# Convolution, sorted-edge graph attention and an expert layer over image nodes

A Trainium2 kernel in raw Bass, and a series of changes to it. Each change is traced through the code, then its result is given.

SP moves whole tensors by DMA, pool issues the indirect gathers and scatters, PE does the matmuls, ACT the exponentials and DVE most of the arithmetic. DVE turns the sorted edge keys into one row of destinations per partition, and `pairs` counts the 64-column pairs of chunks that the widest row needs. The edge loop then runs two 32-column chunks per trip over double buffers (`gathered`, `headrow`, `state`), with scans that carry a running maximum, a weight sum and weighted features from `state[last]` into `state[u]`. SP writes each finished chunk to `state_d`, pool later gathers one row per node from it into `last_rows`, and a carry joins nodes that cross partitions. Named semaphores order all of this, between engines and between dependent DVE instructions.

## The inputs

The reference program's inputs, by name, type and shape:

~~~text
x: float32 [32, 64, 16, 16]
L0_conv_weight: float32 [64, 1, 3, 3]
L0_conv_bias: float32 [64]
L0_conv_scl_in: float32 [64]
L0_conv_srarh_shift: float32 [64]
L0_conv_pad_fill = 0.0
L0_ffn_W_gat: float32 [64, 16]
L0_ffn_att_src: float32 [4, 4]
L0_ffn_att_dst: float32 [4, 4]
L0_ffn_b_gat: float32 [16]
L0_ffn_ln_gamma: float32 [16]
L0_ffn_ln_beta: float32 [16]
L0_ffn_W1: float32 [4, 64, 128]
L0_ffn_b1: float32 [4, 128]
L0_ffn_W2: float32 [4, 128, 64]
L0_ffn_b2: float32 [4, 64]
L0_ffn_edge_index: int32 [2, 262144]
~~~

## The kernel

This version passes the check below. Parts that the changes do not touch are left out, as marked.

~~~python
import concourse.bass as bass
from concourse import mybir
from contextlib import ExitStack
F32 = mybir.dt.float32
I32 = mybir.dt.int32
ALU = mybir.AluOpType
ACT = mybir.ActivationFunctionType
AX = mybir.AxisListType
P = 128
B, C, S = 32, 64, 256
SIDE = 16
NODES = B * S
EDGES = 262144
COLS = EDGES // P
TILES = NODES // P
HALF = B // 2
TOK = HALF * S
CH = 512
NCH = TOK // CH
PAIRS = TOK // P
HEADS, EXP = 4, 4
HE = HEADS * EXP
HID = 2 * C
SRC_BITS = 13
KEY_ONE = 0x20000000
ROW = HE + HEADS
ST = HEADS + HEADS + HE
TC = 32
PAIRW = 2 * TC
NPAIR = COLS // PAIRW
BLK = 64
NBLK = COLS // BLK
NSAMP = NBLK - 1
SROW = NSAMP + 2
GROUP = 8
NGROUP = TILES // GROUP + 1
DROPPED = 9000.0
KEY_END = 2.0 ** -55
BIG = 1.0e30
MAGIC = 12582912.0
FAR = 1 << 20
LN1_EPS, LN2_EPS, LN3_EPS = 1e-6, 1e-5, 1e-5
SLOPE = 0.2
LOG_COLS = 11
LOG_EDGES = 18
def build(nc, A, out):
    ctx = ExitStack()
    with ctx:
        def sb(name, shape, dt=F32):
            return ctx.enter_context(nc.sbuf_tensor(name, shape, dt))
        def sem(name):
            return ctx.enter_context(nc.semaphore(name))
        def dram(name, shape, dt=F32):
            return nc.dram_tensor(name, shape, dt).ap()
# ... lines 55 to 70 left out
        SP_ = SIDE + 2
# ... lines 72 to 74 left out
        LEVELS_T = list(range(LOG_COLS + 1, LOG_EDGES + 1))
        PASSES = 2 * len(LEVELS_T)
# ... lines 77 to 82 left out
        SORTED = at
# ... lines 84 to 165 left out
        psum = [ctx.enter_context(nc.psum_tensor(f"ps{n}", [P, 512], F32)) for n in range(8)]
# ... lines 167 to 183 left out
        CHN = HEADS * (1 + EXP)
        cx = sb("cx", [P, 4, CHN])
        ct = found_flat[0:CHN, 0:12 * P].rearrange("p (a b) -> p a b", a=12)
        cback = sb("cback", [P, ST])
        names = ("edges_in x_in conv_in chan_in pad_in gat_in rows_in w1_in b1_in w2_in b2_in consts pool made "
                 "taps_made dve signs_ready keys_out keys_moved banks_moved ln1_centred ln1_squared ln1_var "
# ... lines 190 to 193 left out
                 "block_ready found_in dfirst_in places_ready first_ready ends_ps idx_ready "
                 "zeros_ready zeros_out heads_out neutral_ready neutral_out gath0 gath1 head_in0 head_in1 "
                 "diffs_ready weights_ready state_ready state_out0 state_out1 "
                 "carry_x carry_t carry_diff carry_w carry_c carry_b carry_row carry_out carry_in carry_idx last_in "
                 "hid_ps hid_ready ex_ps ex_ready node_diff node_w node_var node_std top_ready top_exp "
# ... lines 199 to 202 left out
        def _(sp):
# ... lines 204 to 210 left out
            for h in range(2):
                rows = slice(h * C, (h + 1) * C)
                sp.dma_start(w3[rows, :], A["weight"].rearrange("c a i j -> c (a i j)")).then_inc(s["conv_in"], 16)
                for n, name in enumerate(("bias", "scl_in", "srarh_shift")):
                    sp.dma_start(chan[rows, n:n + 1], A[name].rearrange("(c a) -> c a", a=1)).then_inc(s["chan_in"], 16)
            sp.dma_start(pad_i[:, :], A["pad"].bitcast(I32).rearrange("(a n) -> a n", a=1).broadcast_to([P, 2])) \
              .then_inc(s["pad_in"], 16)
            sp.wait_ge(s["consts"], 1)
            for h in range(2):
                rows = slice(h * C, (h + 1) * C)
                sp.dma_start(wgat[rows, h, :], A["W_gat"]).then_inc(s["gat_in"], 16)
                sp.dma_start(w1[rows, h, :, :], A["W1"].rearrange("e c n -> c e n")).then_inc(s["w1_in"], 16)
            for n, name in enumerate(("att_src", "att_dst")):
                sp.dma_start(rowc[:, n, :], A[name].rearrange("(a h) e -> a (h e)", a=1).broadcast_to([P, HE])) \
                  .then_inc(s["rows_in"], 16)
            for n, name in enumerate(("b_gat", "ln_gamma", "ln_beta")):
                sp.dma_start(rowc[:, 2 + n, :], A[name].rearrange("(a n) -> a n", a=1).broadcast_to([P, HE])) \
                  .then_inc(s["rows_in"], 16)
            with nc.allow_non_contiguous_dma(reason="small weights"):
                sp.dma_start(b1[:, :], A["b1"].rearrange("e n -> n e")).then_inc(s["b1_in"], 16)
            sp.dma_start(w2[:, :, :], A["W2"].rearrange("e n c -> n e c")).then_inc(s["w2_in"], 16)
            sp.dma_start(b2[:, :], A["b2"].rearrange("(a e) c -> a (e c)", a=1)).then_inc(s["b2_in"], 16)
            sp.wait_ge(s["zeros_ready"], 1)
            for rows, n in ((heads_d, HEADS), (state_d, ST)):
                sp.dma_start(rows.rearrange("(p t) h -> p (t h)", p=P).rearrange("p (a t) -> p a t", a=n),
                             zeros[:, :].rearrange("p (a t) -> p a t", a=1).broadcast_to([P, n, COLS])) \
                  .then_inc(s["zeros_out"], 16)
            sp.wait_ge(s["neutral_ready"], 1)
            sp.dma_start(carry_d.rearrange("(p t) s -> p (t s)", p=P), neutral).then_inc(s["neutral_out"], 16)
            sp.wait_ge(s["table_ready"], 1)
            sp.dma_start(rows_d.rearrange("(t p) r -> p t r", p=P), table[:, :, :]).then_inc(s["rows_out"], 16)
            sp.dma_start(adst_d.rearrange("(t p) r -> p t r", p=P), adst[:, :, :]).then_inc(s["adst_out"], 16)
            sp.wait_ge(s["sorted_ready"], 1)
            sp.dma_start(keys_d, keys[SORTED][:, :].bitcast(I32)).then_inc(s["keysort_out"], 16)
            sp.wait_ge(s["dests_ready"], 1)
            sp.dma_start(dests_d, dests).then_inc(s["dests_out"], 16)
            sp.wait_ge(s["pairs_ready"], 1)
            pairs = sp.value_load(pairs_i[0:1, 0:1], min_val=1, max_val=NPAIR)
            sp.wait_ge(s["heads_out"], 16 * TILES)
            heads_v = heads_d.rearrange("(p t) h -> p t h", p=P)
            state_v = state_d.rearrange("(p t) s -> p t s", p=P)
            for u in range(2):
                sp.dma_start(headrow[u][:, :, :], heads_v[:, u * TC:(u + 1) * TC, :]).then_inc(s[f"head_in{u}"], 16)
            with sp.Fori(0, NPAIR - 1) as i:
                with sp.If(i + 1 < pairs):
                    for u in range(2):
                        sp.wait_ge(s["state_ready"], i * 2 + (u + 1))
                        sp.dma_start(state_v[:, bass.ds(i * PAIRW + u * TC, TC), :], state[u][:, :, :]) \
                          .then_inc(s[f"state_out{u}"], 16)
                        sp.dma_start(headrow[u][:, :, :], heads_v[:, bass.ds(i * PAIRW + (u * TC + PAIRW), TC), :]) \
                          .then_inc(s[f"head_in{u}"], 16)
                with sp.Else():
                    pass
            sp.wait_ge(s["edges_done"], 1)
            for u in range(2):
                sp.dma_start(state_v[:, bass.ds(pairs * PAIRW + (u * TC - PAIRW), TC), :], state[u][:, :, :]) \
                  .then_inc(s[f"state_out{u}"], 16)
            for u in range(2):
                sp.wait_ge(s[f"state_out{u}"], pairs * 16)
            sp.sem_inc(s["states_out"], 1)
            sp.wait_ge(s["carry_out"], 16)
            sp.dma_start(carried, carry_d.rearrange("(t p) s -> p t s", p=P)).then_inc(s["carry_in"], 16)
            for c in range(NCH):
                sp.wait_ge(s["final"], c + 1)
                for h in range(2):
# ... lines 276 to 280 left out
        def _(pool):
            steps = [0]
            def settle(ins):
                steps[0] += 1
                ins.then_inc(s["pool"], 1)
                pool.wait_ge(s["pool"], steps[0])
            settle(pool.memset(wgat[:, :, :], 0.0))
            settle(pool.memset(w1, 0.0))
            settle(pool.iota(signs_i[:, 7:8], [[0, 1]], base=0, channel_multiplier=1))
            pool.iota(targets[:, :], [[P, TILES + 1]], base=0, channel_multiplier=1).then_inc(s["consts"], 1)
            pool.wait_ge(s["consts"], 1)
            for tile in (ident, shift1, shift2, blockmean):
# ... lines 293 to 299 left out
            settle(pool.iota(group_i[:, :], [[GROUP * P, NGROUP]], base=0, channel_multiplier=0))
            settle(pool.iota(column, [[1, COLS]], base=0, channel_multiplier=0))
            settle(pool.iota(nodes1k, [[1, GROUP * P]], base=0, channel_multiplier=0))
            settle(pool.memset(blockmean[0:C, 0:C], 1.0 / C))
# ... lines 304 to 315 left out
            settle(pool.memset(neutral, 0.0))
            pool.memset(neutral.rearrange("p (t s) -> p t s", s=ST)[:, :, 0:HEADS], -BIG).then_inc(s["neutral_ready"], 1)
            pool.wait_ge(s["neutral_ready"], 1)
            node_bound, edge_bound, block_bound = (pool.to_reg(n - 1) for n in (NODES, EDGES, P * NBLK))
            def gather_rows(u):
                for t in range(TC):
                    pool.indirect_dma_start(out=gathered[u][:, t, :], out_offset=None, in_=rows_d,
                                            in_offset=bass.IndirectOffsetOnAxis(ap=index[u][:, t:t + 1], axis=0),
                                            bounds_check=node_bound, oob_is_err=False).then_inc(s[f"gath{u}"], 16)
            key_blocks = keys_d.rearrange("p (a b) -> (p a) b", b=BLK)
            pool.wait_ge(s["keysort_out"], 16)
            pool.wait_ge(s["blocks_ready"], 1)
            for j in range(NBLK + 1):
                dst = keys[1 - SORTED][:, j * BLK:(j + 1) * BLK].bitcast(I32) if j < NBLK else prev[:, :]
                pool.indirect_dma_start(out=dst, out_offset=None, in_=key_blocks,
                                        in_offset=bass.IndirectOffsetOnAxis(ap=blocks_i[:, j:j + 1], axis=0),
                                        bounds_check=block_bound, oob_is_err=False).then_inc(s["shared_in"], 16)
            pool.wait_ge(s["rows_out"], 16)
            pool.wait_ge(s["adst_out"], 16)
            pool.wait_ge(s["idx_ready"], 1)
            pool.indirect_dma_start(out=dfirst[:, :], out_offset=None, in_=adst_d,
                                    in_offset=bass.IndirectOffsetOnAxis(ap=dfirst_i[:, :], axis=0),
                                    bounds_check=node_bound, oob_is_err=False).then_inc(s["dfirst_in"], 16)
            gather_rows(0)
            gather_rows(1)
            dest_blocks = dests_d.rearrange("p (a b) -> (p a) b", b=BLK)
            pool.wait_ge(s["dests_out"], 16)
            pool.wait_ge(s["block_ready"], 1)
            pool.wait_ge(s["neutral_out"], 16)
            for t in range(TILES + 1):
                pool.indirect_dma_start(out=found[:, t, :], out_offset=None, in_=dest_blocks,
                                        in_offset=bass.IndirectOffsetOnAxis(ap=block_i[:, t:t + 1], axis=0),
                                        bounds_check=block_bound, oob_is_err=False).then_inc(s["found_in"], 16)
            pool.wait_ge(s["zeros_out"], 32)
            pool.wait_ge(s["places_ready"], 1)
            for t in range(TILES):
                pool.indirect_dma_start(out=heads_d, in_=adst[:, t, :], in_offset=None,
                                        out_offset=bass.IndirectOffsetOnAxis(ap=scat_i[:, 0, t:t + 1], axis=0),
                                        bounds_check=edge_bound, oob_is_err=False).then_inc(s["heads_out"], 16)
            pairs = pool.value_load(pairs_i[0:1, 0:1], min_val=1, max_val=NPAIR)
            with pool.Fori(0, NPAIR - 1) as i:
                with pool.If(i + 1 < pairs):
                    for u in range(2):
                        pool.wait_ge(s["state_ready"], i * 2 + (u + 1))
                        pool.sem_inc(s["refill_begun"], 1)
                        gather_rows(u)
                with pool.Else():
                    pass
            pool.wait_ge(s["neutral_out"], 16)
            pool.wait_ge(s["carry_row"], 1)
            pool.indirect_dma_start(out=carry_d, in_=cback[:, :], in_offset=None,
                                    out_offset=bass.IndirectOffsetOnAxis(ap=cidx_i[:, :], axis=0),
                                    bounds_check=node_bound, oob_is_err=False).then_inc(s["carry_out"], 16)
            pool.wait_ge(s["states_out"], 1)
            for t in range(TILES):
                pool.indirect_dma_start(out=last_rows[:, t, :], out_offset=None, in_=state_d,
                                        in_offset=bass.IndirectOffsetOnAxis(ap=scat_i[:, 1, t:t + 1], axis=0),
                                        bounds_check=edge_bound, oob_is_err=False).then_inc(s["last_in"], 16)
        @block.tensor
        def _(pe):
            T = nc.tensor
            def expert_out(g, e):
                k = g * EXP + e
                pe.wait_ge(s["hid_ready"], k + 1)
                for j in range(4):
                    last = T.matmul(psum[2 + j // 2][:, (j % 2) * EXP * C + e * C:(j % 2) * EXP * C + (e + 1) * C],
                                    hidden[k % 2][:, j * P:(j + 1) * P], w2[:, e, :], start=False,
                                    stop=(e == EXP - 1), skip_group_check=True)
                last.then_inc(s["ex_ps"], 1)
            pe.wait_ge(s["made"], 1)
            pe.wait_ge(s["x_in"], 32)
            with pe.Fori(0, NCH) as i:
                pe.wait_ge(s["ln1_squared"], i)
                T.matmul(ps_centre[:, :], centring[:, :], x_sb[:, bass.ds(i * CH, CH)], start=True, stop=True) \
                    .then_inc(s["ln1_centred"], 1)
                pe.wait_ge(s["ln1_squared"], i + 1)
# ... lines 392 to 396 left out
            def conv(c):
                pe.wait_ge(s["padded_ready"], c + 1)
                if c >= 1:
                    pe.wait_ge(s["x1_ready"], c)
                for k in range(9):
                    last = T.matmul(ps_conv[:, :], taps[:, k, :],
                                    padded[c % 2][:, :, k // 3:k // 3 + SIDE, k % 3:k % 3 + SIDE],
                                    start=(k == 0), stop=(k == 8))
                last.then_inc(s["conv_done"], 1)
# ... lines 406 to 496 left out
        def _(act):
            N = nc.scalar
# ... lines 499 to 542 left out
            act.wait_ge(s["pairs_ready"], 1)
            pairs = act.value_load(pairs_i[0:1, 0:1], min_val=1, max_val=NPAIR)
            with act.Fori(0, NPAIR) as i:
                with act.If(i < pairs):
                    for u in range(2):
                        act.wait_ge(s["diffs_ready"], i * 2 + (u + 1))
                        N.activation(weight, diff, ACT.Exp).then_inc(s["weights_ready"], 1)
                with act.Else():
                    pass
            act.wait_ge(s["carry_diff"], 1)
# ... lines 553 to 560 left out
        def _(dve):
            V = nc.vector
            done = [0]
            def link(ins):
                done[0] += 1
                ins.then_inc(s["dve"], 1)
                dve.wait_ge(s["dve"], done[0])
            V.memset(zeros[:, :], 0.0).then_inc(s["zeros_ready"], 1)
            V.memset(eps[:, 0:1], LN1_EPS)
            V.memset(eps[:, 1:2], LN2_EPS)
            V.memset(eps[:, 2:3], LN3_EPS)
            V.memset(sources[:, COLS:COLS + PAIRW], 0)
            dve.wait_ge(s["consts"], 1)
            for b in range(7):
                ins = V.tensor_scalar(signs_i[:, b:b + 1], signs_i[:, 7:8], b, 1, ALU.logical_shift_right, ALU.bitwise_and)
            link(ins)
            V.tensor_scalar(signs[:, :], signs_i[:, 0:7], -2.0, 1.0, ALU.mult, ALU.add).then_inc(s["signs_ready"], 1)
            dve.wait_ge(s["edges_in"], 32)
            src_i, dst_i = keys[0][:, :].bitcast(I32), keys[1][:, :].bitcast(I32)
            V.tensor_scalar(src_i, src_i, float(NODES - 1), 0.0, ALU.min, ALU.max)
            link(V.tensor_scalar(dst_i, dst_i, float(NODES), 0.0, ALU.min, ALU.max))
            link(V.tensor_scalar(dst_i, dst_i, SRC_BITS, KEY_ONE, ALU.logical_shift_left, ALU.bitwise_or))
            link(V.tensor_tensor(src_i, src_i, dst_i, ALU.bitwise_or))
            link(V.tensor_scalar(keys[0][:, :], keys[0][:, :], signs[:, 0:1], None, ALU.mult))
            dve.wait_ge(s["pad_in"], 16)
            lo, hi = pad_i[:, 0:1], pad_i[:, 1:2]
            pt = [pad_t[:, n:n + 1] for n in range(6)]
            V.tensor_scalar(pt[0], hi, 20, 0x7FF, ALU.logical_shift_right, ALU.bitwise_and)
            V.tensor_scalar(pt[1], hi, 0xFFFFF, 3, ALU.bitwise_and, ALU.logical_shift_left)
            V.tensor_scalar(pt[2], lo, 29, 7, ALU.logical_shift_right, ALU.bitwise_and)
            V.tensor_scalar(pt[3], lo, 28, 1, ALU.logical_shift_right, ALU.bitwise_and)
            link(V.tensor_scalar(pt[4], hi, 31, 31, ALU.logical_shift_right, ALU.logical_shift_left))
            V.tensor_scalar(pad_f[:, 1:2], pt[0], float(1023 - 127), None, ALU.is_gt)
            link(V.tensor_scalar(pt[0], pt[0], -float(1023 - 127), 0.0, ALU.add, ALU.max))
            link(V.tensor_scalar(pt[0], pt[0], 255.0, None, ALU.min))
            link(V.tensor_scalar(pt[0], pt[0], 23, None, ALU.logical_shift_left))
            link(V.tensor_tensor(pt[1], pt[1], pt[2], ALU.bitwise_or))
            link(V.tensor_tensor(pt[1], pt[1], pt[0], ALU.bitwise_or))
            link(V.tensor_tensor(pt[1], pt[1], pt[3], ALU.add))
            link(V.tensor_tensor(pt[1], pt[1], pt[4], ALU.bitwise_or))
            link(V.tensor_tensor(pad_f[:, 0:1], pt[1].bitcast(F32), pad_f[:, 1:2], ALU.mult))
            for n in range(2):
# ... lines 603 to 612 left out
                def end(ins):
                    link(ins) if signal is None else ins.then_inc(s[signal], 1)
# ... lines 615 to 627 left out
            def norm1(c):
                cs = slice(c * CH, (c + 1) * CH)
                dve.wait_ge(s["ln1_std"], NCH)
                if c >= 2:
                    dve.wait_ge(s["conv_done"], c - 1)
                link(V.reciprocal(rstd, std1[:, cs]))
                V.tensor_tensor(padded[c % 2][:, :, 1:1 + SIDE, 1:1 + SIDE],
                                centred[:, cs].rearrange("p (b r c) -> p b r c", b=2, r=SIDE),
                                rstd.rearrange("p (b r c) -> p b r c", b=2, r=SIDE), ALU.mult) \
                 .then_inc(s["padded_ready"], 1)
                dve.wait_ge(s["padded_ready"], c + 1)
            def round_down(dst, scratch, value, scalar, op):
                link(V.tensor_scalar(scratch, value, scalar, MAGIC, op, ALU.add))
                link(V.tensor_scalar(scratch, scratch, MAGIC, None, ALU.subtract))
                link(V.scalar_tensor_tensor(out=dst, in0=value, scalar=scalar, in1=scratch, op0=op, op1=ALU.is_lt))
                link(V.tensor_tensor(dst, scratch, dst, ALU.subtract))
# ... lines 644 to 657 left out
            def norm2(c):
                cs = slice(c * CH, (c + 1) * CH)
                link(V.reciprocal(rstd, std2[:, cs]))
                V.tensor_tensor(ln2[:, cs], ln2[:, cs], rstd, ALU.mult).then_inc(s["ln2_ready"], 1)
                dve.wait_ge(s["ln2_ready"], c + 1)
            def keep_rows(c):
                dve.wait_ge(s["h_done"], c + 1)
                hp = ps_h[:, 0:CH // P * (2 * HE + 2)].rearrange("p (j n) -> p j n", n=2 * HE + 2)
                for h in range(2):
                    t0 = h * PAIRS + 4 * c
                    V.tensor_copy(table[:, t0:t0 + 4, 0:HE], hp[:, :, h * HE:(h + 1) * HE])
                    ins = V.tensor_copy(vtok[:, 0, t0:t0 + 4], hp[:, :, 2 * HE + h])
                ins.then_inc(s["h_used"], 1)
# ... lines 671 to 733 left out
            link(V.tensor_scalar(share[:, 4:5], share[:, 4:5], 1.0, None, ALU.max))
            V.tensor_scalar(share[:, 7:8], share[:, 4:5], float(BLK), None, ALU.mult)
            link(V.tensor_tensor(share[:, 6:7], share[:, 4:5], share[:, 2:3], ALU.mult))
            V.tensor_scalar(blocks_i[:, 0:NBLK], share_f[:, 0:NBLK], share[:, 6:7], float(P * NBLK - 1), ALU.add, ALU.min)
            V.tensor_scalar(blocks_i[:, NBLK:NBLK + 1], share[:, 6:7], -1.0, 0.0, ALU.add, ALU.max) \
             .then_inc(s["blocks_ready"], 1)
            dve.wait_ge(s["shared_in"], 16 * (NBLK + 1))
            dve.wait_ge(s["blocks_ready"], 1)
            own = keys[1 - at]
            own_i = own[:, :].bitcast(I32)
            kept = sources[:, 0:COLS].bitcast(F32)
            real = same
            far = [keys[at][:, :].bitcast(I32), found_flat[:, 0:COLS].bitcast(I32)]
            moves = found_flat[:, COLS:2 * COLS].bitcast(I32)
            dve.wait_ge(s["neutral_out"], 16)
            dve.wait_ge(s["zeros_out"], 32)
            dve.wait_ge(s["keysort_out"], 16)
            link(V.tensor_scalar(kept, column, share[:, 7:8], None, ALU.is_lt))
            link(V.scalar_tensor_tensor(out=real[:, :], in0=own[:, :], scalar=KEY_END, in1=kept,
                                        op0=ALU.is_lt, op1=ALU.mult, accum_out=share[:, 8:9]))
            V.tensor_copy(kept[:, 0:1], real[:, 0:1])
            link(V.tensor_tensor(kept[:, 1:COLS], own[:, 1:COLS], own[:, 0:COLS - 1], ALU.not_equal))
            link(V.tensor_tensor(kept[:, 1:COLS], kept[:, 1:COLS], real[:, 1:COLS], ALU.mult))
            link(V.tensor_tensor_scan(times[:, :], ones[:, 0:1].broadcast_to([P, COLS]), kept, 0.0, ALU.mult, ALU.add))
            V.tensor_copy(srow[:, SROW - 1:SROW], times[:, COLS - 1:COLS]).then_inc(s["width"], 1)
            link(V.scalar_tensor_tensor(out=real[:, :], in0=column, scalar=1.0, in1=times[:, :], op0=ALU.add, op1=ALU.subtract))
            link(V.tensor_tensor(far[0], real[:, :], kept, ALU.mult))
            f = 0
            for b in range(LOG_COLS):
                k = 1 << b
                link(V.tensor_scalar(moves, far[f], k, None, ALU.bitwise_and))
                V.copy_predicated(own_i[:, 0:COLS - k], moves[:, k:COLS], own_i[:, k:COLS])
                link(V.scalar_tensor_tensor(out=far[1 - f], in0=moves, scalar=0.0, in1=far[f], op0=ALU.is_equal, op1=ALU.mult))
                link(V.copy_predicated(far[1 - f][:, 0:COLS - k], moves[:, k:COLS], far[f][:, k:COLS]))
                f = 1 - f
            dve.wait_ge(s["width_max"], 1)
            link(V.tensor_reduce(pairs_f[:, 0:1], ps_conv[0:1, 128:256], AX.X, ALU.max))
            link(V.tensor_scalar(pairs_f[:, 0:1], pairs_f[:, 0:1], float(PAIRW - 1), 1.0 / PAIRW, ALU.add, ALU.mult))
            link(V.tensor_scalar(pairs_f[:, 0:1], pairs_f[:, 0:1], (1.0 / PAIRW - 1.0) / 2.0, MAGIC, ALU.add, ALU.add))
            link(V.tensor_scalar(pairs_f[:, 0:1], pairs_f[:, 0:1], MAGIC, 1.0, ALU.subtract, ALU.max))
            V.tensor_copy(pairs_i[:, :], pairs_f[:, 0:1]).then_inc(s["pairs_ready"], 1)
            width = srow[:, SROW - 1:SROW]
            within, behind_v = far[1 - f].bitcast(F32), moves.bitcast(F32)
            link(V.tensor_scalar(sources[:, 0:COLS], own_i, NODES - 1, None, ALU.bitwise_and))
            for u in range(2):
                V.tensor_copy(index[u][:, :], sources[:, u * TC:(u + 1) * TC])
            V.tensor_scalar(own_i, own_i, SRC_BITS, (1 << (SRC_BITS + 2)) - 1, ALU.logical_shift_right, ALU.bitwise_and)
            link(V.tensor_scalar(within, column, width, None, ALU.is_lt))
            V.scalar_tensor_tensor(out=real[:, :], in0=far[f], scalar=share[:, 8:9], in1=column, op0=ALU.subtract, op1=ALU.add)
            link(V.tensor_scalar(behind_v, within, -DROPPED, DROPPED, ALU.mult, ALU.add))
            link(V.tensor_tensor(real[:, :], real[:, :], within, ALU.mult))
            V.tensor_tensor(times[:, 0:COLS - 1], real[:, 1:COLS], real[:, 0:COLS - 1], ALU.subtract)
            V.tensor_scalar(times[:, COLS - 1:COLS], real[:, COLS - 1:COLS], -1.0, None, ALU.mult)
            V.tensor_tensor(dests, own_i, behind_v, ALU.max).then_inc(s["dests_ready"], 1)
            dve.wait_ge(s["dests_ready"], 1)
            V.tensor_scalar(dfirst_i[:, :], dests[:, 0:1], float(NODES - 1), None, ALU.min).then_inc(s["idx_ready"], 1)
            V.tensor_scalar(srow[:, 0:NSAMP], dests.rearrange("p (a b) -> p a b", b=BLK)[:, 1:NBLK, 0], 0.0, None, ALU.add)
            V.tensor_scalar(srow[:, NSAMP:NSAMP + 1], share[:, 2:3], float(COLS), None, ALU.mult)
            V.tensor_copy(border[:, 3:4], dests[:, 0:1])
            V.tensor_scalar(share[:, 9:10], share[:, 2:3], 0.0, None, ALU.is_gt)
            link(V.tensor_scalar(prev[:, 0:1], prev[:, BLK - 1:BLK], SRC_BITS, (1 << (SRC_BITS + 2)) - 1,
                                 ALU.logical_shift_right, ALU.bitwise_and))
            V.tensor_copy(border[:, 1:2], prev[:, 0:1])
# ... lines 797 to 799 left out
            V.tensor_copy(border[:, 0:1], flags[:, 0:1]).then_inc(s["border_ready"], 1)
            link(V.tensor_tensor(same[:, 1:COLS], dests[:, 1:COLS], dests[:, 0:COLS - 1], ALU.is_equal))
            V.memset(same[:, 0:1], 1.0)
            link(V.scalar_tensor_tensor(out=same[:, 1:COLS], in0=behind_v[:, 1:COLS], scalar=0.0, in1=same[:, 1:COLS],
                                        op0=ALU.is_gt, op1=ALU.max))
            dve.wait_ge(s["border_moved"], 1)
# ... lines 806 to 854 left out
            link(V.tensor_tensor(found[:, :, :], found[:, :, :],
                                 targets[:, :].rearrange("p (t a) -> p t a", a=1).broadcast_to([P, TILES + 1, BLK]), ALU.is_lt))
            link(V.tensor_reduce(place[:, :], found[:, :, :], AX.X, ALU.add))
            link(V.scalar_tensor_tensor(out=place[:, :], in0=block_f[:, :], scalar=float(BLK), in1=place[:, :],
# ... lines 859 to 874 left out
            V.memset(top_e[1][:, :, TC:TC + 1], 0.0)
            V.memset(state[1][:, TC - 1, HEADS:ST], 0.0)
            link(V.memset(state[1][:, TC - 1, 0:HEADS], -BIG))
            STEPS = 8
            pairs = dve.value_load(pairs_i[0:1, 0:1], min_val=1, max_val=NPAIR)
            def edge_chunk(i, u):
                off = i * PAIRW + u * TC
                step = [0]
                def after(ins):
                    step[0] += 1
                    ins.then_inc(s["edge_step"], 1)
                    dve.wait_ge(s["edge_step"], i * (2 * STEPS) + (u * STEPS + step[0]))
                g, st, last = gathered[u], state[u], 1 - u
                ad, top = adst_e[u], top_e[u]
                sm, mult = same[:, bass.ds(off, TC)], times[:, bass.ds(off, TC)]
                def by_head(row):
                    return row.rearrange("p (a t) -> p a t", a=1).broadcast_to([P, HEADS, TC])
                dve.wait_ge(s[f"gath{u}"], i * (16 * TC) + 16 * TC)
                dve.wait_ge(s[f"head_in{u}"], i * 16 + 16)
                dve.wait_ge(s[f"state_out{u}"], i * 16)
                dve.wait_ge(s["state_ready"], i * 2 + u)
                V.tensor_scalar(fresh, sm, -1.0, BIG, ALU.add, ALU.mult)
                after(V.tensor_scalar(behind, mult, 0.0, -BIG, ALU.is_equal, ALU.mult))
                after(V.tensor_tensor(masked, g[:, :, HE:ROW].rearrange("p t h -> p h t"), by_head(behind), ALU.add))
                for h in range(HEADS):
                    V.tensor_tensor_scan(st[:, :, h], fresh, masked[:, h, :], state[last][:, TC - 1, h:h + 1],
                                         ALU.add, ALU.max)
                    ins = V.tensor_tensor_scan(ad[:, h, :], sm, headrow[u][:, :, h], adst_e[last][:, h, TC - 1:TC],
                                               ALU.mult, ALU.add)
                V.tensor_copy(top[:, :, 0:1], top_e[last][:, :, TC:TC + 1])
                V.tensor_copy(index[u][:, :], sources[:, bass.ds(off + PAIRW, TC)])
                after(ins)
                V.tensor_tensor(raw[:, 0], masked, ad, ALU.add)
                after(V.tensor_tensor(raw[:, 1], st[:, :, 0:HEADS].rearrange("p t h -> p h t"), ad, ALU.add))
                V.scalar_tensor_tensor(out=raw[:, 0], in0=raw[:, 0], scalar=SLOPE, in1=raw[:, 0], op0=ALU.mult, op1=ALU.max)
                after(V.scalar_tensor_tensor(out=top[:, :, 1:TC + 1], in0=raw[:, 1], scalar=SLOPE, in1=raw[:, 1],
                                             op0=ALU.mult, op1=ALU.max))
                V.tensor_tensor(diff[:, 0], raw[:, 0], top[:, :, 1:TC + 1], ALU.subtract)
                after(V.tensor_tensor(diff[:, 1], top[:, :, 0:TC], top[:, :, 1:TC + 1], ALU.subtract))
                V.tensor_scalar(diff[:, 1], diff[:, 1], 0.0, None, ALU.min).then_inc(s["diffs_ready"], 1)
                dve.wait_ge(s["weights_ready"], i * 2 + (u + 1))
                V.tensor_tensor(diff[:, 0], weight[:, 1], by_head(sm), ALU.mult)
                after(V.tensor_tensor(raw[:, 0], weight[:, 0], by_head(mult), ALU.mult))
                for h in range(HEADS):
                    ins = V.tensor_tensor(part[:, h], g[:, :, h * EXP:(h + 1) * EXP].rearrange("p t e -> p e t"),
                                          raw[:, 0, h:h + 1, :].broadcast_to([P, EXP, TC]), ALU.mult)
                after(ins)
                for h in range(HEADS):
                    c = HEADS + h
                    V.tensor_tensor_scan(st[:, :, c], diff[:, 0, h], raw[:, 0, h], state[last][:, TC - 1, c:c + 1],
                                         ALU.mult, ALU.add)
                    for e in range(EXP):
                        c = 2 * HEADS + h * EXP + e
                        ins = V.tensor_tensor_scan(st[:, :, c], diff[:, 0, h], part[:, h, e],
                                                   state[last][:, TC - 1, c:c + 1], ALU.mult, ALU.add)
                ins.then_inc(s["state_ready"], 1)
                assert step[0] == STEPS
            with dve.Fori(0, NPAIR) as i:
                with dve.If(i < pairs):
                    for u in range(2):
                        edge_chunk(i, u)
                with dve.Else():
                    pass
            dve.wait_ge(s["state_ready"], pairs * 2)
            dve.sem_inc(s["edges_done"], 1)
            lastrow = state[1][:, TC - 1, :]
            cg = [cx[:, n, :].rearrange("p (h k) -> p h k", h=HEADS) for n in range(4)]
            V.tensor_copy(cg[0], lastrow[:, 0:HEADS].rearrange("p (h a) -> p h a", a=1).broadcast_to([P, HEADS, 1 + EXP]))
            V.tensor_copy(cg[1][:, :, 0:1], lastrow[:, HEADS:2 * HEADS].rearrange("p (h a) -> p h a", a=1))
            V.tensor_copy(cg[1][:, :, 1:1 + EXP], lastrow[:, 2 * HEADS:ST].rearrange("p (h e) -> p h e", h=HEADS))
            V.tensor_copy(cg[2], adst_e[1][:, :, TC - 1:TC].broadcast_to([P, HEADS, 1 + EXP]))
            link(V.tensor_tensor(cidx_f[:, :], flags[:, 0:1], flags[:, 1:2], ALU.mult))
            V.tensor_copy(cx[:, 3, :], cidx_f[:, 0:1].broadcast_to([P, CHN])).then_inc(s["carry_x"], 1)
            dve.wait_ge(s["carry_t"], 1)
            link(V.tensor_copy(ct[:, 0:4, :], ps_centre[0:CHN, :].rearrange("p (a b) -> p a b", a=4)))
            M_, V_, D_, C_ = (ct[:, n, :] for n in range(4))
            link(V.tensor_scalar(ct[:, 4, :], C_, -1.0, BIG, ALU.add, ALU.mult))
            link(V.tensor_tensor_scan(ct[:, 8, :], ct[:, 4, :], M_, -BIG, ALU.add, ALU.max))
            V.tensor_tensor(ct[:, 9, :], ct[:, 8, :], D_, ALU.add)
# ... lines 954 to 972 left out
            V.tensor_copy(cback[:, HEADS:2 * HEADS].rearrange("p (h a) -> p h a", a=1), bv[:, :, 0:1])
            V.tensor_copy(cback[:, 2 * HEADS:ST].rearrange("p (h e) -> p h e", h=HEADS), bv[:, :, 1:1 + EXP]) \
             .then_inc(s["carry_row"], 1)
            dve.wait_ge(s["last_in"], 16 * TILES)
            dve.wait_ge(s["carry_in"], 16)
            link(V.tensor_scalar(nsm[0], empty[:, :], -BIG, None, ALU.mult))
            ec = nsm[0].rearrange("p (t a) -> p t a", a=1).broadcast_to([P, TILES, HEADS])
            link(V.tensor_tensor(nt[0], last_rows[:, :, 0:HEADS], ec, ALU.add))
            link(V.tensor_tensor(nt[1], nt[0], carried[:, :, 0:HEADS], ALU.max))
# ... lines 982 to 988 left out
            V.tensor_tensor(tri.rearrange("p a t h -> p a (t h)"), tri.rearrange("p a t h -> p a (t h)"),
                            nt[2].rearrange("p (a t) h -> p a (t h)", a=1).broadcast_to([P, 3, NH4]), ALU.subtract) \
             .then_inc(s["node_diff"], 1)
            dve.wait_ge(s["node_w"], 1)
            def spread(x):
                return x.rearrange("p t (h a) -> p t h a", a=1).broadcast_to([P, TILES, HEADS, EXP])
# ... lines 995 to 1007 left out
            def per_row(n):
                return rowc[:, n:n + 1, :].broadcast_to([P, TILES, HE])
            def per_node(x):
                return x.rearrange("p (t a) -> p t a", a=1).broadcast_to([P, TILES, HE])
# ... lines 1012 to 1033 left out
            def per_four(x):
                return x.rearrange("p (t a) -> p t a", a=1).broadcast_to([P, TILES, EXP])
# ... lines 1036 to 1042 left out
            def finish(c):
                dve.wait_ge(s["out_ps"], c + 1)
                cs = slice(c * CH, (c + 1) * CH)
                V.tensor_tensor(x_sb[:, cs], x_sb[:, cs], psum[c % 2][:, :], ALU.add).then_inc(s["final"], 1)
# ... lines 1047 to 1056 left out
def kernel(**inputs):
# ... lines 1058 to 1062 left out
    for name, value in inputs.items():
# ... lines 1064 to 1071 left out
        args[short] = nc.dram_tensor("in_" + short, a.shape, mybir.dt.from_np(a.dtype), kind="ExternalInput").ap()
    out = nc.dram_tensor("out", (B, C, SIDE, SIDE), F32, kind="ExternalOutput").ap()
# ... lines 1074 to 1076 left out
~~~

## The check

Each version is built for the chip and then run in the instruction-level simulator with its race detector on. The run must end, and the outputs must be finite and agree with the reference within bounds. A version can fail by a data race (a PSUM bank conflict among them), a semaphore race, a deadlock, NaN or inf, wrong values, a read of memory that it has not written, or a refusal by the build. The simulator fills memory that was never written with NaN and refuses most reads of bytes that still belong to an earlier tile.

## Change 1, to the kernel above

This one passes the check and is taken as given; some later changes start from it.

~~~diff
--- before.py
+++ after.py
@@ -231,9 +231,8 @@
             sp.dma_start(w2[:, :, :], A["W2"].rearrange("e n c -> n e c")).then_inc(s["w2_in"], 16)
             sp.dma_start(b2[:, :], A["b2"].rearrange("(a e) c -> a (e c)", a=1)).then_inc(s["b2_in"], 16)
             sp.wait_ge(s["zeros_ready"], 1)
-            for rows, n in ((heads_d, HEADS), (state_d, ST)):
-                sp.dma_start(rows.rearrange("(p t) h -> p (t h)", p=P).rearrange("p (a t) -> p a t", a=n),
-                             zeros[:, :].rearrange("p (a t) -> p a t", a=1).broadcast_to([P, n, COLS])) \
+            for h in range(HEADS):
+                sp.dma_start(heads_d.rearrange("(p t) h -> p (t h)", p=P)[:, h * COLS:(h + 1) * COLS], zeros[:, :]) \
                   .then_inc(s["zeros_out"], 16)
             sp.wait_ge(s["neutral_ready"], 1)
             sp.dma_start(carry_d.rearrange("(p t) s -> p (t s)", p=P), neutral).then_inc(s["neutral_out"], 16)
~~~

## Change 2, to the kernel above

~~~diff
--- before.py
+++ after.py
@@ -892,7 +892,6 @@
                 dve.wait_ge(s[f"gath{u}"], i * (16 * TC) + 16 * TC)
                 dve.wait_ge(s[f"head_in{u}"], i * 16 + 16)
                 dve.wait_ge(s[f"state_out{u}"], i * 16)
-                dve.wait_ge(s["state_ready"], i * 2 + u)
                 V.tensor_scalar(fresh, sm, -1.0, BIG, ALU.add, ALU.mult)
                 after(V.tensor_scalar(behind, mult, 0.0, -BIG, ALU.is_equal, ALU.mult))
                 after(V.tensor_tensor(masked, g[:, :, HE:ROW].rearrange("p t h -> p h t"), by_head(behind), ALU.add))
~~~

The change removes the wait on `state_ready` for `i * 2 + u` near the start of `edge_chunk`. Two things are to be checked: whether the scans that read `state[last][:, TC - 1, ...]` remain ordered after the previous chunk's final scans wrote it, and whether the rewrites of shared scratch such as `diff`, `raw` and `part` remain ordered after the previous chunk's last reads of them.

A chunk's 20 final scans write columns 4 to 23 of `state[u]`, and the next chunk reads them as `state[last][:, TC - 1, ...]`. Ahead of its first such read, the next chunk issues `fresh`, `behind` and `masked` and waits twice through `after`, on `edge_step` counts raised by `behind` and by `masked`. The Trainium skill's page "PSUM — Partial Sum Buffer" states that VectorE's queue is strict FIFO and that an increment attached to an instruction fires on its completion. Both instructions stand behind the old scans in that queue, so the two waits put the scans in the past.

`diff`, `raw` and `part` are last read by those same 20 scans. The next chunk first writes `raw[:, 0]` after its third `after`, `diff` after its fifth and `part` after its seventh, all behind the same two waits. What is written earlier, `fresh`, `behind` and `masked`, was last read before the previous chunk's fourth `after` had passed. The wait for `pairs * 2` still closes the loop.

Verdict: it passes the check.

Result: the version passed the check.

## Change 3, on top of change 1

~~~diff
--- before.py
+++ after.py
@@ -345,7 +345,7 @@
                 pool.indirect_dma_start(out=found[:, t, :], out_offset=None, in_=dest_blocks,
                                         in_offset=bass.IndirectOffsetOnAxis(ap=block_i[:, t:t + 1], axis=0),
                                         bounds_check=block_bound, oob_is_err=False).then_inc(s["found_in"], 16)
-            pool.wait_ge(s["zeros_out"], 32)
+            pool.wait_ge(s["zeros_out"], 16 * HEADS)
             pool.wait_ge(s["places_ready"], 1)
             for t in range(TILES):
                 pool.indirect_dma_start(out=heads_d, in_=adst[:, t, :], in_offset=None,
@@ -745,7 +745,7 @@
             far = [keys[at][:, :].bitcast(I32), found_flat[:, 0:COLS].bitcast(I32)]
             moves = found_flat[:, COLS:2 * COLS].bitcast(I32)
             dve.wait_ge(s["neutral_out"], 16)
-            dve.wait_ge(s["zeros_out"], 32)
+            dve.wait_ge(s["zeros_out"], 16 * HEADS)
             dve.wait_ge(s["keysort_out"], 16)
             link(V.tensor_scalar(kept, column, share[:, 7:8], None, ALU.is_lt))
             link(V.scalar_tensor_tensor(out=real[:, :], in0=own[:, :], scalar=KEY_END, in1=kept,
@@ -891,7 +891,6 @@
                 dve.wait_ge(s[f"gath{u}"], i * (16 * TC) + 16 * TC)
                 dve.wait_ge(s[f"head_in{u}"], i * 16 + 16)
                 dve.wait_ge(s[f"state_out{u}"], i * 16)
-                dve.wait_ge(s["state_ready"], i * 2 + u)
                 V.tensor_scalar(fresh, sm, -1.0, BIG, ALU.add, ALU.mult)
                 after(V.tensor_scalar(behind, mult, 0.0, -BIG, ALU.is_equal, ALU.mult))
                 after(V.tensor_tensor(masked, g[:, :, HE:ROW].rearrange("p t h -> p h t"), by_head(behind), ALU.add))
@@ -927,6 +926,7 @@
                         ins = V.tensor_tensor_scan(st[:, :, c], diff[:, 0, h], part[:, h, e],
                                                    state[last][:, TC - 1, c:c + 1], ALU.mult, ALU.add)
                 ins.then_inc(s["state_ready"], 1)
+                dve.wait_ge(s["state_ready"], i * 2 + (u + 1))
                 assert step[0] == STEPS
             with dve.Fori(0, NPAIR) as i:
                 with dve.If(i < pairs):
@@ -934,7 +934,6 @@
                         edge_chunk(i, u)
                 with dve.Else():
                     pass
-            dve.wait_ge(s["state_ready"], pairs * 2)
             dve.sem_inc(s["edges_done"], 1)
             lastrow = state[1][:, TC - 1, :]
             cg = [cx[:, n, :].rearrange("p (h k) -> p h k", h=HEADS) for n in range(4)]
~~~

The change raises both `zeros_out` waits to `16 * HEADS`, moves the `state_ready` wait from the start of `edge_chunk` to its end, and removes the one before `edges_done`. Two things are to be checked: whether the moved wait orders `state[last]` reads and `edges_done` after the preceding chunk's scans, and whether the new `zeros_out` count equals the total its DMAs add.

The last scan of chunk (`i`, `u`) raises `state_ready` to `i * 2 + (u + 1)`, and the moved line waits for exactly that number right behind it. The next chunk, which reads this buffer as `state[last]`, starts only after that. In the last chunk `i` is `pairs` - 1 and `u` is 1, so the wait asks for (`pairs` - 1) * 2 + 2 = `pairs` * 2, the same count as the removed line. `edges_done` and the copies from `lastrow` follow it, and trips with `i` at or past `pairs` issue no scan. The increment waited for belongs to an instruction already queued that needs nothing further, so the stream cannot block on itself.

In the version it starts from, SP issues `HEADS` = 4 fills of `heads_d`, each adding 16 to `zeros_out`: 64 in all. `16 * HEADS` is 64 in both the pool and the dve wait. The count is reachable, and as it is the full total, it stands for all four fills before the scatter and before dve goes on.

Verdict: it passes the check.

Result: the version passed the check.

## Change 4, on top of change 1

~~~diff
--- before.py
+++ after.py
@@ -250,13 +250,13 @@
             state_v = state_d.rearrange("(p t) s -> p t s", p=P)
             for u in range(2):
                 sp.dma_start(headrow[u][:, :, :], heads_v[:, u * TC:(u + 1) * TC, :]).then_inc(s[f"head_in{u}"], 16)
-            with sp.Fori(0, NPAIR - 1) as i:
-                with sp.If(i + 1 < pairs):
+            with sp.Fori(1, NPAIR) as i:
+                with sp.If(i < pairs):
                     for u in range(2):
-                        sp.wait_ge(s["state_ready"], i * 2 + (u + 1))
-                        sp.dma_start(state_v[:, bass.ds(i * PAIRW + u * TC, TC), :], state[u][:, :, :]) \
+                        sp.wait_ge(s["state_ready"], i * 2 + (u - 1))
+                        sp.dma_start(state_v[:, bass.ds(i * PAIRW + (u * TC - PAIRW), TC), :], state[u][:, :, :]) \
                           .then_inc(s[f"state_out{u}"], 16)
-                        sp.dma_start(headrow[u][:, :, :], heads_v[:, bass.ds(i * PAIRW + (u * TC + PAIRW), TC), :]) \
+                        sp.dma_start(headrow[u][:, :, :], heads_v[:, bass.ds(i * PAIRW + u * TC, TC), :]) \
                           .then_inc(s[f"head_in{u}"], 16)
                 with sp.Else():
                     pass
~~~

The change runs the SP loop from 1 to `NPAIR` instead of 0 to `NPAIR - 1` and rewrites its guard, wait and offsets. Two things are to be checked: whether the `state_ready` wait and the `state_v` offset name the same finished chunk of `state[u]`, and whether the `headrow` refills cover the same in-range chunks of `heads_v`, as often as `edge_chunk` waits for them.

The last scan of chunk (j, `u`) raises `state_ready` to 2j + `u` + 1. In the new loop the trip `i` stores chunk j = `i` - 1: the offset `i * PAIRW + (u * TC - PAIRW)` is 64(`i` - 1) + 32`u`, and the wait `i * 2 + (u - 1)` is 2(`i` - 1) + `u` + 1. Both name the same chunk. The smallest wait, at `i` = 1 and `u` = 0, is for 1, and the smallest offset is 0, so neither goes negative. `pairs` - 1 trips pass the guard; with the closing DMA each `state_out` semaphore still receives `pairs` * 16, as SP's closing wait asks.

`headrow[u]` is loaded once before the loop for columns 32`u` on. Trip `i` then loads columns 64`i` + 32`u` for `i` = 1 to `pairs` - 1, which ends below `pairs` * 64, at most 2048. That makes `pairs` loads per buffer, and `edge_chunk` waits for `i * 16 + 16`, at most `pairs` * 16. Each refill stands behind the wait for the chunk that last read the buffer.

Verdict: it passes the check.

Result: the version passed the check.

## Change 5, on top of change 4

~~~diff
--- before.py
+++ after.py
@@ -231,8 +231,9 @@
             sp.dma_start(w2[:, :, :], A["W2"].rearrange("e n c -> n e c")).then_inc(s["w2_in"], 16)
             sp.dma_start(b2[:, :], A["b2"].rearrange("(a e) c -> a (e c)", a=1)).then_inc(s["b2_in"], 16)
             sp.wait_ge(s["zeros_ready"], 1)
-            for h in range(HEADS):
-                sp.dma_start(heads_d.rearrange("(p t) h -> p (t h)", p=P)[:, h * COLS:(h + 1) * COLS], zeros[:, :]) \
+            for rows, n in ((heads_d, HEADS), (state_d, ST)):
+                sp.dma_start(rows.rearrange("(p t) h -> p (t h)", p=P).rearrange("p (a t) -> p a t", a=n),
+                             zeros[:, :].rearrange("p (a t) -> p a t", a=1).broadcast_to([P, n, COLS])) \
                   .then_inc(s["zeros_out"], 16)
             sp.wait_ge(s["neutral_ready"], 1)
             sp.dma_start(carry_d.rearrange("(p t) s -> p (t s)", p=P), neutral).then_inc(s["neutral_out"], 16)
~~~

The change replaces the four `heads_d` fills with two broadcast fills from `zeros`, one of `heads_d` and one of `state_d`. Two things are to be checked: whether the increments of `zeros_out` by the two fills match its waits in the pool and dve streams, and whether the `state_d` fill has landed before any `state_out0` or `state_out1` DMA writes the same rows.

The tuple has two entries, so SP issues two fills, each adding 16 to `zeros_out`: 32 in all. They cover [128, 4, 2048] elements of `heads_d` and [128, 24, 2048] of `state_d`, which are all the rows of each. Pool and dve both wait for 32, the whole total, so neither passes until every engine of both fills has posted its part. Repeating `zeros` in the source by a broadcast names each destination element once.

The first `state_out0` DMA stands in SP's stream behind `sp.wait_ge(s["heads_out"], 16 * TILES)`, a count of 1024. `heads_out` is raised only by pool's 64 scatters, and these stand behind `pool.wait_ge(s["zeros_out"], 32)`. The chain is thus: both fills landed, scatters issued and completed, SP released, state DMAs issued. The fill of `state_d` cannot land on top of a stored chunk, whichever DMA engine carries it, and the same chain puts the zeros of `heads_d` before its scatters and its later loads into `headrow`.

Verdict: it passes the check.

Result: the version passed the check.

## Change 6, on top of change 2

~~~diff
--- before.py
+++ after.py
@@ -934,7 +934,6 @@
                         edge_chunk(i, u)
                 with dve.Else():
                     pass
-            dve.wait_ge(s["state_ready"], pairs * 2)
             dve.sem_inc(s["edges_done"], 1)
             lastrow = state[1][:, TC - 1, :]
             cg = [cx[:, n, :].rearrange("p (h k) -> p h k", h=HEADS) for n in range(4)]
~~~

The change removes the wait for `pairs * 2` on `state_ready` after the edge loop, in a version whose `edge_chunk` has no `state_ready` wait. Two things are to be checked: whether `edges_done` is raised only after the last scans into `state[0]` and `state[1]` have completed, and whether the copies from `lastrow` are ordered after the last scans into `state[1]`.

The eighth `after` of a chunk waits for the multiplies into `part`. Behind it come 4 * 5 = 20 scans into columns 4 to 23 of `st`, and only the last raises `state_ready`. In the version it starts from, the removed line was DVE's one wait on that semaphore. The scans of `state[0]` are covered by the waits of the chunk after them; those of the last chunk, into `state[1]`, are covered by nothing. The Trainium skill's page "PSUM — Partial Sum Buffer" states that semaphore ops run on the sequencer, which waits for dispatch and not completion. `edges_done` can thus rise too early for SP's closing DMA from `state[1]`.

`lastrow` is `state[1][:, TC - 1, :]`. The copy into `cg[0]` reads columns 0 to 3, whose scans the third `after` covers. The next copy reads `lastrow[:, HEADS:2 * HEADS]`, columns 4 to 7, written by scans that no wait follows: an unsynchronised read of `state[1]`. It comes next in DVE's own stream, with no hop through SP, so this fault is met first.

Verdict: it fails with a data race.

Result: the version failed with a data race.

~~~text
RaceCondition: Single-core race (core 0)
READ(state1) without proper synchronization with prior op WRITE(state1) which is DVE instruction #1940, but this READ is only synchronized with DVE instructions through #1939.
Prior Instruction I-4041 : DVE TensorScalarPtr wait:S[edge_step]>=R[DVE_tmp_3880] out=[dt.float32@state1_set+4:[[768, 128], [24, 32]]] in=[dt.float32@work_set+968:[[4096, 128], [1, 32]], dt.float32@state0_set+748:[[768, 128], [1, 1]], dt.float32@work_set+712:[[4096, 128], [1, 32]]] op0=AluOpType.mult reverse0=False op1=AluOpType.add reverse1=False apply_transpose=False is_tensor_scalar_addr=False is_scalar_tensor_tensor=True is_tensor_tensor_scan=True negate_second_output=False 
Current Instruction I-4067 : DVE TensorCopy out=[dt.float32@cx_set+20:[[80, 128], [5, 4]]] in=[dt.float32@state1_set+748:[[768, 128], [1, 4]]] 
~~~

## Change 7, to the kernel above

~~~diff
--- before.py
+++ after.py
@@ -935,7 +935,6 @@
                         edge_chunk(i, u)
                 with dve.Else():
                     pass
-            dve.wait_ge(s["state_ready"], pairs * 2)
             dve.sem_inc(s["edges_done"], 1)
             lastrow = state[1][:, TC - 1, :]
             cg = [cx[:, n, :].rearrange("p (h k) -> p h k", h=HEADS) for n in range(4)]
~~~

The change removes the wait for `pairs * 2` on `state_ready` between the edge loop and `edges_done`, keeping the wait inside `edge_chunk`. Two things are to be checked: whether the copies into `cg` that read `lastrow` follow the completed writes of `state[1]`, and whether the SP DMAs released by `edges_done` read `state[u]` only after the final chunk's scans have finished.

In the last chunk `i` is `pairs` - 1 and `u` is 1, so the wait kept in `edge_chunk` asks for (`pairs` - 1) * 2 + 1, one less than `pairs` * 2. That covers the chunk before it, which wrote `state[0]`. The chunk then passes its eight `after` waits, the last on the multiplies into `part`, and issues 20 scans into columns 4 to 23 of `state[1]`. No later DVE line waits for the increment that makes `pairs` * 2. The copy into `cg[0]` reads columns 0 to 3, which the third `after` covers. The copy of `lastrow[:, HEADS:2 * HEADS]` reads columns 4 to 7 with no completion wait since the scans that wrote them: a race on `state[1]`.

The SP side is a second fault. `dve.sem_inc(s["edges_done"], 1)` is not attached to a scan and no wait for the last scans stands before it, so it does not report that the scans are finished, and SP's closing DMA may read `state[1]` early. The copies follow in DVE's own stream without passing through SP, so their read is met first.

Verdict: it fails with a data race.

Result: the version failed with a data race.

~~~text
RaceCondition: Single-core race (core 0)
READ(state1) without proper synchronization with prior op WRITE(state1) which is DVE instruction #1940, but this READ is only synchronized with DVE instructions through #1939.
Prior Instruction I-4043 : DVE TensorScalarPtr wait:S[edge_step]>=R[DVE_tmp_3880] out=[dt.float32@state1_set+4:[[768, 128], [24, 32]]] in=[dt.float32@work_set+968:[[4096, 128], [1, 32]], dt.float32@state0_set+748:[[768, 128], [1, 1]], dt.float32@work_set+712:[[4096, 128], [1, 32]]] op0=AluOpType.mult reverse0=False op1=AluOpType.add reverse1=False apply_transpose=False is_tensor_scalar_addr=False is_scalar_tensor_tensor=True is_tensor_tensor_scan=True negate_second_output=False 
Current Instruction I-4069 : DVE TensorCopy out=[dt.float32@cx_set+20:[[80, 128], [5, 4]]] in=[dt.float32@state1_set+748:[[768, 128], [1, 4]]] 
~~~
